# Rework of the kernel's tail: split last weight chunk, reordered up-projection units, and a new GpSimd/Vector division of the final adds

A Trainium2 kernel in raw Bass, reviewed for correctness before it was run.

## The reference

~~~python
import numpy as np
import jax
import jax.numpy as jnp
def _softmax(x, axis=-1):
    return jax.nn.softmax(x, axis=axis)
def _gelu(x):
    return jax.nn.gelu(x, approximate=True)
def _silu(x):
    return jax.nn.silu(x)
def _sigmoid(x):
    return jax.nn.sigmoid(x)
def _layernorm(x, axis=-1, eps=1e-05):
    m = jnp.mean(x, axis=axis, keepdims=True)
    v = jnp.var(x, axis=axis, keepdims=True)
    return (x - m) / jnp.sqrt(v + eps)
def _scatter_add(tgt, idx, src, axis=0):
    return tgt.at[idx].add(src)
def _segment_sum(src, seg, n):
    return jax.ops.segment_sum(src, seg, n)
kernel_name = 'mk_cond_seq_d1_seqx_r2_d9a2a7'
def setup_inputs(seed: int=0):
    np.random.seed(seed)
    _w = jnp.asarray
    def _rec_inputs():
        import jax
        import jax.numpy as jnp
        _rk = jax.random.key(seed)
        x = -0.000125 + 0.9999 * jax.random.normal(jax.random.fold_in(_rk, 1), (4, 1024, 512), jnp.float32)
        _lenS = 1024 - jax.random.randint(jax.random.fold_in(_rk, 7), (4,), 0, max(1, 1024 // 4) + 1, jnp.int32)
        _lenS2 = 1024 - jax.random.randint(jax.random.fold_in(_rk, 8), (4,), 0, max(1, 1024 // 4) + 1, jnp.int32)
        cond_256 = 0.0061147 + 1.02565 * jax.random.normal(jax.random.fold_in(_rk, 11), (4, 128), jnp.float32)
        return (x, cond_256)
    x, cond_256 = _rec_inputs()
    def _L0_cond_setup():
        import jax, jax.numpy as jnp
        import numpy as np
        DIM = 512
        BN = 128
        H = 128
        DELTA_SCALE = 0.1
        key = jax.random.key(seed)
        ks = jax.random.split(key, 10)
        B, L = (16, 1024)
        def init(k, shape, fan_in):
            bound = 1.0 / np.sqrt(fan_in)
            return jax.random.uniform(k, shape, jnp.float32, -bound, bound)
        return {'x': jax.random.normal(ks[0], (B, L, DIM), jnp.float32), 'h_lang': jax.random.normal(ks[1], (B, H), jnp.float32), 'Wd': init(ks[2], (BN, DIM), DIM), 'bd': init(ks[3], (BN,), DIM), 'Wu': init(ks[4], (DIM, BN), BN), 'bu': init(ks[5], (DIM,), BN), 'Wdd': init(ks[6], (BN * DIM, H), H), 'bdd': init(ks[7], (BN * DIM,), H), 'Wdu': init(ks[8], (DIM * BN, H), H), 'bdu': init(ks[9], (DIM * BN,), H)}
    _L0_cond_all = _L0_cond_setup()
    _L0_cond_in = {k: v for k, v in _L0_cond_all.items() if k in ('Wd', 'bd', 'Wu', 'bu', 'Wdd', 'bdd', 'Wdu', 'bdu')}
    del _L0_cond_all
    return {'x': x, 'cond_256': cond_256, 'L0_cond_Wd': _L0_cond_in['Wd'], 'L0_cond_bd': _L0_cond_in['bd'], 'L0_cond_Wu': _L0_cond_in['Wu'], 'L0_cond_bu': _L0_cond_in['bu'], 'L0_cond_Wdd': _L0_cond_in['Wdd'], 'L0_cond_bdd': _L0_cond_in['bdd'], 'L0_cond_Wdu': _L0_cond_in['Wdu'], 'L0_cond_bdu': _L0_cond_in['bdu']}
def reference(x, cond_256, L0_cond_Wd, L0_cond_bd, L0_cond_Wu, L0_cond_bu, L0_cond_Wdd, L0_cond_bdd, L0_cond_Wdu, L0_cond_bdu):
    import jax
    import jax.numpy as jnp
    def _L0_cond_ref(x, h_lang, Wd, bd, Wu, bu, Wdd, bdd, Wdu, bdu):
        import jax, jax.numpy as jnp
        import numpy as np
        DIM = 512
        BN = 128
        H = 128
        DELTA_SCALE = 0.1
        B, L, D = x.shape
        dWd = ((h_lang @ Wdd.T + bdd) * DELTA_SCALE).reshape(B, BN, D)
        dWu = ((h_lang @ Wdu.T + bdu) * DELTA_SCALE).reshape(B, D, BN)
        Wd_b = Wd + dWd
        Wu_b = Wu + dWu
        down = jax.nn.relu(jnp.einsum('bld,bnd->bln', x, Wd_b) + bd)
        up = jnp.einsum('bln,bdn->bld', down, Wu_b) + bu
        return x + up
    x = _L0_cond_ref(x, cond_256, L0_cond_Wd, L0_cond_bd, L0_cond_Wu, L0_cond_bu, L0_cond_Wdd, L0_cond_bdd, L0_cond_Wdu, L0_cond_bdu)
    return x
_drawn_inputs = setup_inputs
def setup_inputs(seed=0):
    import zlib
    import numpy as np
    out = dict(_drawn_inputs(seed))
    spreads = {}
    factors = {'L0_cond_bd': 4.991}
    for name, (base, spread) in spreads.items():
        noise = np.random.default_rng([zlib.crc32(name.encode()), seed]).standard_normal(out[name].shape)
        drawn = base * np.exp(spread * noise) if base else spread * noise
        out[name] = jnp.asarray(drawn.astype(out[name].dtype))
    for name, factor in factors.items():
        out[name] = (out[name] * factor).astype(out[name].dtype)
    return out
~~~

## The kernel before

This version passed the check below.

~~~python
from contextlib import ExitStack
import concourse.bass as bass
from concourse import mybir
P = 128
QUAD = 32
B, L, D, N, H = 4, 1024, 512, 128, 128
DELTA_SCALE = 0.1
K = 16
CHUNK_ROWS = P * K
R = H // QUAD
Q = P // QUAD
COLS = K * QUAD
SLOTS = 4
CHUNKS = D * N // CHUNK_ROWS
GROUPS = CHUNKS // SLOTS
TURN_CHUNKS = 2 * SLOTS
TURNS = CHUNKS // TURN_CHUNKS
SQ = SLOTS * Q
PART = SQ * B
PAIR = 2
TILE = 32
FILL = PAIR * (TILE + Q * B)
FILL_STEP = TILE + Q * B
ORDER = (0, 2, 1, 3)
W_RING = 4
T_RING = 4
T_RING_U = 6
C = D // P
I = L // P
UNIT_I = 2
DOWN_UNITS = B * I // UNIT_I
BATCH_UNITS = I // UNIT_I
BANK_C = 2
BANK_RING = 4
X_BANKS = DOWN_UNITS * C // BANK_C
X_PIECES = 2 * B
PIECE_UNITS = DOWN_UNITS // X_PIECES
XT_RING = 3
HALF = D // 2
QD = D // 4
HALF_I = 2
QUARTER_I = 4
HALF_UNITS = B * I // HALF_I
QUARTER_UNITS = B * I // QUARTER_I
UP_UNITS = HALF_UNITS + 2 * QUARTER_UNITS
POOL_UNITS = 18
UP_RING = 3
DOWN_AT = {t: 1 + 3 * (t // SLOTS) + t % SLOTS for t in range(19) if t % SLOTS != SLOTS - 1}
assert list(DOWN_AT.values()) == list(range(1, DOWN_UNITS))
UP_FIRST = 19
UP_COUNT = (2, 1, 2, 1, 2, 1, 2, 1, 2, 1, 3)
UP_AT = {UP_FIRST + n: list(range(sum(UP_COUNT[:n]), sum(UP_COUNT[:n + 1]))) for n in range(len(UP_COUNT))}
UP_BEFORE_LAST = 20
UP_BEFORE_TURN = 21
assert sum(UP_COUNT) == POOL_UNITS
X_LOAD_AT = {0: 0, 1: 1, 3: 2, 6: 3, 9: 4, 11: 5, 14: 6, 17: 7}
def later(count, back):
    return not isinstance(count, int) or count >= back
def hyper_adapter(nc, x, cond, Wd, bd, Wu, bu, Wdd, bdd, Wdu, bdu, out):
    fp32 = mybir.dt.float32
    ALU = mybir.AluOpType
    ACT = mybir.ActivationFunctionType
    wdd_chunks = Wdd.rearrange("(c p k) h -> c p (k h)", p=P, k=K)
    wdu_chunks = Wdu.rearrange("(c p k) h -> c p (k h)", p=P, k=K)
    x_rows = x.rearrange("b (p i) d -> b p i d", p=P)
    out_rows = out.rearrange("b (p i) d -> b p i d", p=P)
    ctx = ExitStack()
    with ctx:
        def sb(name, shape, dt=fp32):
            return ctx.enter_context(nc.sbuf_tensor(name, shape, dt))
        def pb(name, shape, dt=fp32):
            return ctx.enter_context(nc.psum_tensor(name, shape, dt))
        def sem(name):
            return ctx.enter_context(nc.semaphore(name))
        xs = sb("xs", [P, B, I, D])
        w = sb("w", [P, W_RING, K * H])
        wt = sb("wt", [P, T_RING_U, R, COLS])
        g_rows = sb("g_rows", [P, 2, COLS])
        wd_b = sb("wd_b", [P, C, B, N])
        wu_b = sb("wu_b", [P, B, D])
        down = sb("down", [P, B, I, P])
        xt = sb("xt", [P, XT_RING, C, UNIT_I * P])
        up_s = sb("up_s", [P, UP_RING, 2 * HALF])
        base_d = sb("base_d", [P, D])
        fold = sb("fold", [P, PART])
        base_u = sb("base_u", [P, D])
        st = sb("st", [P, R, FILL])
        ident = sb("ident", [P, P])
        bu_all = sb("bu_all", [P, D])
        bd_col = sb("bd_col", [P, 1])
        h32 = sb("h32", [P, R, B])
        cond_rows = xt[0:B, 0, 0, 0:H].rearrange("b (r i) -> b r i", i=QUAD)
        cond_rep = xt[0:B, 0, 1:3, :].rearrange("b c (r q i) -> b (c r) q i", q=Q, i=QUAD)
        nat = [down[:, b, 0:C, :] for b in range(B)]
        bdd_nat = nat[1].rearrange("p c n -> p (c n)")
        wu_nat, bdu_nat = nat[2], nat[3]
        acc = [pb(f"acc{n}", [P, COLS]) for n in range(2)]
        gt = pb("gt", [P, C, P])
        dn = pb("dn", [P, UNIT_I * P])
        bank = [pb(f"bank{n}", [P, HALF_I * HALF]) for n in range(BANK_RING)]
        cond_loaded = sem("cond_loaded")
        base_d_loaded = sem("base_d_loaded")
        base_u_loaded = sem("base_u_loaded")
        w_loaded = [sem(f"w_loaded{n}") for n in range(W_RING)]
        x_loaded = [sem(f"x_loaded{h}") for h in range(X_PIECES)]
        ident_zeroed = sem("ident_zeroed")
        ident_ready = sem("ident_ready")
        st_zeroed = sem("st_zeroed")
        cond_spread = sem("cond_spread")
        cond_turned = sem("cond_turned")
        h_copied = sem("h_copied")
        st_ready = sem("st_ready")
        base_d_summed = sem("base_d_summed")
        base_u_summed = sem("base_u_summed")
        fold_ready = sem("fold_ready")
        base_turned = sem("base_turned")
        base_ready = sem("base_ready")
        wt_ready = sem("wt_ready")
        pair_summed = sem("pair_summed")
        g_ready = sem("g_ready")
        g_turned = sem("g_turned")
        part1_added = sem("part1_added")
        group_ready = sem("group_ready")
        group_added = sem("group_added")
        x_turned = sem("x_turned")
        x_copied = sem("x_copied")
        down_summed = sem("down_summed")
        down_ready = sem("down_ready")
        bu_added = sem("bu_added")
        up_summed = sem("up_summed")
        up_copied = sem("up_copied")
        pool_final = sem("pool_final")
        dve_final = sem("dve_final")
        out_stored = sem("out_stored")
        block = ctx.enter_context(nc.Block())
        def unit_at(v):
            if v < HALF_UNITS:
                i0 = v % (I // HALF_I) * HALF_I
                return v // (I // HALF_I), slice(i0, i0 + HALF_I), slice(0, HALF)
            quarter, v = 2 + (v - HALF_UNITS) // QUARTER_UNITS, (v - HALF_UNITS) % QUARTER_UNITS
            i0 = v % (I // QUARTER_I) * QUARTER_I
            return v // (I // QUARTER_I), slice(i0, i0 + QUARTER_I), slice(quarter * QD, (quarter + 1) * QD)
        def unit_x(v):
            b, rows, cols = unit_at(v)
            return xs[:, b, rows, cols]
        def unit_sums(v, bank_or_copy):
            b, rows, cols = unit_at(v)
            return bank_or_copy.rearrange("p (i d) -> p i d", d=cols.stop - cols.start)
        @block.sync
        def _(sp):
            def load_chunk(c, chunk, slot):
                if later(c, W_RING):
                    sp.wait_ge(wt_ready, c - W_RING + 1)
                sp.dma_start(w[:, slot, :], chunk).then_inc(w_loaded[slot], 16)
            def load_x(h):
                i = slice(h % 2 * I // 2, (h % 2 + 1) * I // 2)
                sp.dma_start(xs[:, h // 2, i], x_rows[h // 2, :, i]).then_inc(x_loaded[h], 16)
            def turn(it):
                for u in range(TURN_CHUNKS):
                    c = TURN_CHUNKS * it + u
                    load_chunk(c, wdd_chunks[TURN_CHUNKS * it + u // SLOTS * SLOTS + ORDER[u % SLOTS]],
                               u % W_RING)
                    if u == 1 and isinstance(it, int):
                        load_base_d()
                    if u == 3 and isinstance(it, int):
                        load_base_u()
            def load_base_d():
                sp.dma_start(base_d[:], Wd).then_inc(base_d_loaded, 16)
                sp.dma_start(bdd_nat, bdd.rearrange("(n d) -> n d", d=D)).then_inc(base_d_loaded, 16)
            def load_base_u():
                sp.dma_start(wu_nat, Wu.rearrange("(d c) n -> d c n", c=C)).then_inc(base_u_loaded, 16)
                sp.dma_start(bdu_nat, bdu.rearrange("(d c n) -> d c n", c=C, n=N)).then_inc(base_u_loaded, 16)
                sp.dma_start(bu_all[:], bu.rearrange("(o d) -> o d", o=1).to_broadcast([P, D])
                             ).then_inc(base_u_loaded, 16)
                sp.dma_start(bd_col[:], bd.rearrange("(p o) -> p o", o=1)).then_inc(base_u_loaded, 16)
            sp.dma_start(cond_rows, cond.rearrange("b (r i) -> b r i", i=QUAD)).then_inc(cond_loaded, 16)
            turn(0)
            with sp.Fori(1, TURNS) as it:
                turn(it)
            for t in range(CHUNKS):
                if t in X_LOAD_AT:
                    load_x(X_LOAD_AT[t])
                load_chunk(CHUNKS + t, wdu_chunks[t // SLOTS * SLOTS + ORDER[t % SLOTS]], t % W_RING)
            stores = 0
            for b in range(B):
                sp.wait_ge(pool_final, (b + 1) * I // HALF_I)
                sp.dma_start(out_rows[b, :, :, 0:HALF], xs[:, b, :, 0:HALF]).then_inc(out_stored, 16)
                stores += 1
            sp.wait_ge(pool_final, POOL_UNITS)
            for v in range(UP_UNITS - QUARTER_UNITS, UP_UNITS):
                sp.wait_ge(dve_final, v - POOL_UNITS + 1)
                b, rows, _ = unit_at(v)
                sp.dma_start(out_rows[b, :, rows, HALF:D], xs[:, b, rows, HALF:D]).then_inc(out_stored, 16)
                stores += 1
            sp.wait_ge(out_stored, 16 * stores)
        @block.vector
        def _(dve):
            dve.wait_ge(cond_loaded, 16)
            nc.vector.tensor_copy(cond_rep, cond_rows.unsqueeze(2).to_broadcast([B, R, Q, QUAD])
                                  ).then_inc(cond_spread, 1)
            dve.wait_ge(cond_turned, 1)
            nc.vector.tensor_copy(h32[:], gt[:, 0, 0:R * B].rearrange("p (r b) -> p r b", b=B)
                                  ).then_inc(h_copied, 1)
            dve.wait_ge(h_copied, 1)
            dve.wait_ge(st_zeroed, 1)
            for q in range(Q):
                rows = slice(QUAD * q, QUAD * (q + 1))
                place = st[rows].rearrange("p r (s z) -> p r s z", z=FILL_STEP)[:, :, :, q * B:(q + 1) * B]
                nc.vector.tensor_copy(place, h32[rows].unsqueeze(2).to_broadcast([QUAD, R, PAIR, B])
                                      ).then_inc(st_ready, 1)
            def transpose(slot, tslot, loaded, summed):
                dve.wait_ge(w_loaded[slot], loaded)
                if summed is not None:
                    dve.wait_ge(pair_summed, summed)
                nc.vector.transpose(wt[:, tslot].rearrange("p r (k j) -> p k r j", j=QUAD),
                                    w[:, slot, :].rearrange("p (k r h) -> p k r h", r=R, h=QUAD)
                                    ).then_inc(wt_ready, 1)
            def add_up_group(g):
                n = g - GROUPS
                d = slice(n * D // GROUPS, (n + 1) * D // GROUPS)
                total = wu_b[:, :, d].rearrange("p b (s c) -> p c s b", c=C)
                base = base_u[:, d].rearrange("p (s c) -> p c s", c=C)
                parts = gt[:].rearrange("p c (a s b) -> p c a s b", s=SQ, b=B)
                dve.wait_ge(g_turned, g + 1)
                nc.vector.tensor_tensor(total, parts[:, :, 1], base.unsqueeze(3).to_broadcast([P, C, SQ, B]),
                                        ALU.add).then_inc(part1_added, 1)
                dve.wait_ge(part1_added, n + 1)
                nc.vector.tensor_tensor(total, parts[:, :, 0], total, ALU.add).then_inc(group_added, 1)
            def turn(it):
                for u in range(TURN_CHUNKS):
                    c = TURN_CHUNKS * it + u
                    transpose(u % W_RING, u % T_RING, 16 * (2 * it + u // W_RING + 1),
                              SLOTS * it + u // PAIR - 1 if later(c, T_RING) else None)
                    if u == 3 and isinstance(it, int):
                        dve.wait_ge(ident_ready, 1)
                        nc.vector.tensor_tensor(fold[:], ident[:, 0:PART], ident[:, PART:P], ALU.add
                                                ).then_inc(fold_ready, 1)
                        dve.wait_ge(base_d_loaded, 16 * 2)
                        nc.vector.scalar_tensor_tensor(base_d[:], bdd_nat, DELTA_SCALE, base_d[:],
                                                       ALU.mult, ALU.add).then_inc(base_d_summed, 1)
                    if u == 5 and isinstance(it, int):
                        dve.wait_ge(base_u_loaded, 16 * 4)
                        nc.vector.scalar_tensor_tensor(wu_nat, bdu_nat, DELTA_SCALE, wu_nat,
                                                       ALU.mult, ALU.add).then_inc(base_u_summed, 1)
            turn(0)
            with dve.Fori(1, TURNS) as it:
                turn(it)
            def finish_unit(v):
                dve.wait_ge(bu_added, DOWN_UNITS)
                dve.wait_ge(up_summed, v + 1)
                nc.vector.tensor_tensor(unit_x(v), unit_sums(v, bank[v % BANK_RING][:]), unit_x(v), ALU.add
                                        ).then_inc(dve_final, 1)
            dve.wait_ge(base_ready, 1)
            for t in range(CHUNKS):
                c, pair = CHUNKS + t, t // PAIR
                ring = T_RING_U // PAIR
                summed = CHUNKS // PAIR + (pair - ring + 1 if pair >= ring else pair - 1)
                transpose(t % W_RING, t % T_RING_U, 16 * (c // W_RING + 1),
                          summed if pair < T_RING // PAIR or pair >= ring else None)
                if t % SLOTS == 2 and t > SLOTS:
                    add_up_group(c // SLOTS - 1)
            for v in range(POOL_UNITS, UP_BEFORE_TURN):
                finish_unit(v)
            add_up_group(2 * GROUPS - 1)
            for v in range(UP_BEFORE_TURN, UP_UNITS):
                finish_unit(v)
        @block.scalar
        def _(act):
            def copy_group(g, n):
                act.wait_ge(pair_summed, PAIR * (g + 1))
                if later(g, 2):
                    act.wait_ge(g_turned, g - 1)
                nc.scalar.activation(g_rows[:, n].rearrange("p (j k) -> p j k", k=K),
                                     acc[n][:].rearrange("p (k j) -> p j k", k=K),
                                     ACT.Copy, scale=DELTA_SCALE).then_inc(g_ready, 1)
            def store_group(g):
                act.wait_ge(g_turned, g + 1)
                nc.scalar.activation(wd_b[:, :, :, bass.ds(g * SQ, SQ)].rearrange("p c b s -> p c s b"),
                                     gt[:, :, 0:PART].rearrange("p c (s b) -> p c s b", b=B), ACT.Copy
                                     ).then_inc(group_ready, 1)
            def turn(it):
                for n in range(2):
                    if n == 1 or not isinstance(it, int):
                        copy_group(2 * it + n - 1, 1 - n)
                        store_group(2 * it + n - 1)
                    if n == 1 and isinstance(it, int):
                        act.wait_ge(base_turned, 1)
                        nc.scalar.activation(base_u[:].rearrange("n (d c) -> n c d", c=C),
                                             bank[1][:].rearrange("n (c d) -> n c d", c=C), ACT.Copy
                                             ).then_inc(base_ready, 1)
            turn(0)
            with act.Fori(1, TURNS) as it:
                turn(it)
            def copy_x(m):
                j, c0 = m // 2, m % 2 * BANK_C
                act.wait_ge(x_turned, m + 1)
                if j >= XT_RING:
                    act.wait_ge(down_summed, j - XT_RING + 1)
                nc.scalar.activation(xt[:, j % XT_RING, c0:c0 + BANK_C, :],
                                     bank[m % BANK_RING][:].rearrange("p (c l) -> p c l", c=BANK_C),
                                     ACT.Copy).then_inc(x_copied, 1)
            def copy_down(j):
                act.wait_ge(down_summed, j + 1)
                b, i0 = j // BATCH_UNITS, j % BATCH_UNITS * UNIT_I
                nc.scalar.activation(down[:, b, i0:i0 + UNIT_I, :],
                                     dn[:].rearrange("p (i l) -> p i l", i=UNIT_I),
                                     ACT.Relu, bias=bd_col[:]).then_inc(down_ready, 1)
            def copy_up(v):
                act.wait_ge(up_summed, v + 1)
                if v >= UP_RING:
                    act.wait_ge(pool_final, v - UP_RING + 1)
                nc.scalar.activation(up_s[:, v % UP_RING], bank[v % BANK_RING][:], ACT.Copy
                                     ).then_inc(up_copied, 1)
            def copy_x_unit(j):
                copy_x(2 * j)
                copy_x(2 * j + 1)
            copy_group(GROUPS - 1, (GROUPS - 1) % 2)
            copy_x_unit(0)
            store_group(GROUPS - 1)
            copy_x_unit(1)
            act.wait_ge(base_u_loaded, 16 * 4)
            copy_down(0)
            for t in range(CHUNKS):
                if t % SLOTS == 2:
                    g = (CHUNKS + t) // SLOTS
                    copy_group(g, g % 2)
                if t in DOWN_AT:
                    if DOWN_AT[t] + 1 < DOWN_UNITS:
                        copy_x_unit(DOWN_AT[t] + 1)
                    copy_down(DOWN_AT[t])
                for v in UP_AT.get(t, ()):
                    copy_up(v)
        @block.gpsimd
        def _(pool):
            nc.gpsimd.memset(ident[:], 0.0).then_inc(ident_zeroed, 1)
            pool.wait_ge(ident_zeroed, 1)
            nc.gpsimd.affine_select(out=ident[:], in_=ident[:], compare_op=ALU.not_equal, fill=1.0,
                                    base=0, pattern=[[-1, P]], channel_multiplier=1
                                    ).then_inc(ident_ready, 1)
            nc.gpsimd.memset(st[:], 0.0).then_inc(st_zeroed, 1)
            pool.wait_ge(base_u_loaded, 16 * 4)
            bu_pair = bu_all[:].unsqueeze(1).to_broadcast([P, UNIT_I, D])
            for j in range(DOWN_UNITS):
                b, i0 = j // BATCH_UNITS, j % BATCH_UNITS * UNIT_I
                pool.wait_ge(x_turned, 2 * (j + 1))
                nc.gpsimd.tensor_tensor(xs[:, b, i0:i0 + UNIT_I], xs[:, b, i0:i0 + UNIT_I], bu_pair, ALU.add
                                        ).then_inc(bu_added, 1)
            for v in range(POOL_UNITS):
                pool.wait_ge(bu_added, DOWN_UNITS)
                pool.wait_ge(up_copied, v + 1)
                nc.gpsimd.tensor_tensor(unit_x(v), unit_sums(v, up_s[:, v % UP_RING]), unit_x(v), ALU.add
                                        ).then_inc(pool_final, 1)
        @block.tensor
        def _(pe):
            pe.wait_ge(cond_spread, 1)
            pe.wait_ge(ident_ready, 1)
            for r in range(R):
                last = nc.tensor.transpose(gt[:, 0, r * B:(r + 1) * B],
                                           cond_rep[:, r].rearrange("b q i -> b (q i)"), ident[0:B, 0:B])
            last.then_inc(cond_turned, 1)
            def sum_pair(c, low, slot, a):
                pe.wait_ge(wt_ready, c + PAIR)
                for r in range(R):
                    for h in range(PAIR):
                        place = 2 * (r % 2) + h
                        last = nc.tensor.matmul(a[TILE * place:TILE * (place + 1)],
                                                st[:, r, low * TILE:(low + 1) * TILE], wt[:, slot + h, r],
                                                start=low == 0 and r < 2, stop=low == 1 and r >= 2)
                last.then_inc(pair_summed, 1)
            def turn_down_group(g, n):
                pe.wait_ge(g_ready, g + 1)
                if later(g, 1):
                    pe.wait_ge(group_ready, g)
                for k in range(C):
                    nc.tensor.matmul(gt[:, k, 0:PART], g_rows[:, n, k * P:(k + 1) * P], fold[:],
                                     start=True, stop=False)
                    pick = ident[:, bass.ds(g * SQ, SQ)].unsqueeze(2).to_broadcast([P, SQ, B])
                    last = nc.tensor.matmul(gt[:, k, 0:PART], base_d[:, k * P:(k + 1) * P], pick,
                                            start=False, stop=True)
                last.then_inc(g_turned, 1)
            def turn_up_group(g):
                pe.wait_ge(g_ready, g + 1)
                if g == GROUPS:
                    pe.wait_ge(group_ready, GROUPS)
                else:
                    pe.wait_ge(group_added, g - GROUPS)
                for k in range(C):
                    last = nc.tensor.transpose(gt[:, k], g_rows[:, g % 2, k * P:(k + 1) * P], ident[:])
                last.then_inc(g_turned, 1)
            pe.wait_ge(st_ready, Q)
            def turn(it):
                for u in range(TURN_CHUNKS):
                    c, s, n = TURN_CHUNKS * it + u, u % SLOTS, u // SLOTS
                    if s == 0 and later(it, 1):
                        pe.wait_ge(g_ready, 2 * it + n - 1)
                    if s % PAIR == 0:
                        sum_pair(c, s // PAIR, u % T_RING, acc[n][:])
                    if u == 6 and isinstance(it, int):
                        pe.wait_ge(base_u_summed, 1)
                        for k in range(C):
                            last = nc.tensor.transpose(bank[1][:, k * P:(k + 1) * P], wu_nat[:, k], ident[:])
                        last.then_inc(base_turned, 1)
                    if u == 1 and not isinstance(it, int):
                        turn_down_group(2 * it - 1, 1)
                    if u == SLOTS + 1:
                        if isinstance(it, int):
                            pe.wait_ge(fold_ready, 1)
                            pe.wait_ge(base_d_summed, 1)
                        turn_down_group(2 * it, 0)
            turn(0)
            with pe.Fori(1, TURNS) as it:
                turn(it)
            def turn_x(m):
                j, c0 = m // 2, m % 2 * BANK_C
                b, i0 = j // BATCH_UNITS, j % BATCH_UNITS * UNIT_I
                pe.wait_ge(x_loaded[j // PIECE_UNITS], 16)
                if m < BANK_RING:
                    pe.wait_ge(base_ready, 1)
                else:
                    pe.wait_ge(x_copied, m - BANK_RING + 1)
                for n, (c, i) in enumerate((c, i) for c in range(c0, c0 + BANK_C) for i in range(UNIT_I)):
                    last = nc.tensor.transpose(bank[m % BANK_RING][:, n * P:(n + 1) * P],
                                               xs[:, b, i0 + i, c * P:(c + 1) * P], ident[:])
                last.then_inc(x_turned, 1)
            def down_unit(j):
                pe.wait_ge(group_ready, GROUPS)
                pe.wait_ge(x_copied, 2 * (j + 1))
                if j >= 1:
                    pe.wait_ge(down_ready, j)
                for c in range(C):
                    last = nc.tensor.matmul(dn[:], wd_b[:, c, j // BATCH_UNITS], xt[:, j % XT_RING, c],
                                            start=c == 0, stop=c == C - 1)
                last.then_inc(down_summed, 1)
            def turn_x_unit(j):
                turn_x(2 * j)
                turn_x(2 * j + 1)
            def up_unit(v):
                b, rows, cols = unit_at(v)
                pe.wait_ge(group_added, cols.stop * GROUPS // D)
                pe.wait_ge(down_ready, (b * I + rows.stop) // UNIT_I)
                if v < BANK_RING:
                    pe.wait_ge(x_copied, X_BANKS)
                elif v - BANK_RING < POOL_UNITS:
                    pe.wait_ge(up_copied, v - BANK_RING + 1)
                else:
                    pe.wait_ge(dve_final, v - BANK_RING - POOL_UNITS + 1)
                place = unit_sums(v, bank[v % BANK_RING][:])
                for n, i in enumerate(range(rows.start, rows.stop)):
                    last = nc.tensor.matmul(place[:, n], down[:, b, i], wu_b[:, b, cols], start=True, stop=True)
                last.then_inc(up_summed, 1)
            turn_x_unit(0)
            turn_down_group(GROUPS - 1, (GROUPS - 1) % 2)
            turn_x_unit(1)
            down_unit(0)
            for t in range(CHUNKS):
                c, s, g = CHUNKS + t, t % SLOTS, (CHUNKS + t) // SLOTS
                if t == CHUNKS - PAIR:
                    for v in range(POOL_UNITS, UP_BEFORE_LAST):
                        up_unit(v)
                if s == 0:
                    pe.wait_ge(g_ready, g - 1)
                if s % PAIR == 0:
                    sum_pair(c, s // PAIR, t % T_RING_U, acc[g % 2][:])
                if t == CHUNKS - 1:
                    for v in range(UP_BEFORE_LAST, UP_BEFORE_TURN):
                        up_unit(v)
                if s == SLOTS - 1:
                    turn_up_group(g)
                if t in DOWN_AT:
                    if DOWN_AT[t] + 1 < DOWN_UNITS:
                        turn_x_unit(DOWN_AT[t] + 1)
                    down_unit(DOWN_AT[t])
                for v in UP_AT.get(t, ()):
                    up_unit(v)
            for v in range(UP_BEFORE_TURN, UP_UNITS):
                up_unit(v)
_INS = ['x', 'cond_256', 'L0_cond_Wd', 'L0_cond_bd', 'L0_cond_Wu', 'L0_cond_bu',
        'L0_cond_Wdd', 'L0_cond_bdd', 'L0_cond_Wdu', 'L0_cond_bdu']
_OUTS = [((B, L, D), 'float32')]
def kernel(**inputs):
    import numpy as _np
    import concourse.bacc as _bacc
    from concourse import mybir as _mybir
    from concourse.bass_utils import run_bass_kernel_spmd as _run
    nc = _bacc.Bacc("TRN2", target_bir_lowering=False, num_devices=1)
    arrays, args = {}, []
    for name in _INS:
        a = _np.ascontiguousarray(inputs[name])
        arrays[f"in_{name}_dram"] = a
        args.append(nc.dram_tensor(f"in_{name}_dram", a.shape, _mybir.dt.from_np(a.dtype), kind="ExternalInput").ap())
    for i, (shape, dtype) in enumerate(_OUTS):
        dt = _mybir.dt.from_np(_np.dtype(dtype))
        args.append(nc.dram_tensor(f"out_{i}_dram", shape, dt, kind="ExternalOutput").ap())
    hyper_adapter(nc, *args)
    r = _run(nc, [arrays], core_ids=[0])
    return r.results[0]["out_0_dram"]
~~~

## The change

The change shortens the kernel's tail after the last hyper-network weight chunk arrives. That chunk is loaded, transposed and summed in two halves, so the Vector and Tensor engines start on the first half while the second is still in flight. The up-projection units get an explicit order, `UP_ORDER`. GpSimd finishes exactly the half-width units, while the Vector engine finishes the quarter-width units, arranged so that each batch's output rows can be stored early. One x load is also moved a chunk later, and the last group's PSUM copy leaves the loop and stands behind the remaining up copy.

~~~diff
--- before.py
+++ after.py
@@ -42,19 +42,22 @@
 QUARTER_I = 4
 HALF_UNITS = B * I // HALF_I
 QUARTER_UNITS = B * I // QUARTER_I
 UP_UNITS = HALF_UNITS + 2 * QUARTER_UNITS
-POOL_UNITS = 18
+POOL_UNITS = HALF_UNITS
+UP_ORDER = list(range(HALF_UNITS)) + [16, 17, 18, 19, 24, 25, 26, 27, 20, 28, 21, 29, 22, 30, 23, 31]
+assert sorted(UP_ORDER) == list(range(UP_UNITS))
 UP_RING = 3
 DOWN_AT = {t: 1 + 3 * (t // SLOTS) + t % SLOTS for t in range(19) if t % SLOTS != SLOTS - 1}
 assert list(DOWN_AT.values()) == list(range(1, DOWN_UNITS))
 UP_FIRST = 19
-UP_COUNT = (2, 1, 2, 1, 2, 1, 2, 1, 2, 1, 3)
+UP_COUNT = (2, 1, 2, 1, 2, 1, 2, 1, 2, 1)
 UP_AT = {UP_FIRST + n: list(range(sum(UP_COUNT[:n]), sum(UP_COUNT[:n + 1]))) for n in range(len(UP_COUNT))}
-UP_BEFORE_LAST = 20
-UP_BEFORE_TURN = 21
-assert sum(UP_COUNT) == POOL_UNITS
-X_LOAD_AT = {0: 0, 1: 1, 3: 2, 6: 3, 9: 4, 11: 5, 14: 6, 17: 7}
+UP_BEFORE_LAST = sum(UP_COUNT)
+UP_BEFORE_SUMS = 16
+UP_BEFORE_TURN = 18
+X_LOAD_AT = {0: 0, 2: 1, 3: 2, 6: 3, 9: 4, 11: 5, 14: 6, 17: 7}
+LAST_PARTS = 2
 def later(count, back):
     return not isinstance(count, int) or count >= back
 def hyper_adapter(nc, x, cond, Wd, bd, Wu, bu, Wdd, bdd, Wdu, bdu, out):
     fp32 = mybir.dt.float32
@@ -132,20 +135,21 @@
         pool_final = sem("pool_final")
         dve_final = sem("dve_final")
         out_stored = sem("out_stored")
         block = ctx.enter_context(nc.Block())
-        def unit_at(v):
+        def unit_at(e):
+            v = UP_ORDER[e]
             if v < HALF_UNITS:
                 i0 = v % (I // HALF_I) * HALF_I
                 return v // (I // HALF_I), slice(i0, i0 + HALF_I), slice(0, HALF)
             quarter, v = 2 + (v - HALF_UNITS) // QUARTER_UNITS, (v - HALF_UNITS) % QUARTER_UNITS
             i0 = v % (I // QUARTER_I) * QUARTER_I
             return v // (I // QUARTER_I), slice(i0, i0 + QUARTER_I), slice(quarter * QD, (quarter + 1) * QD)
-        def unit_x(v):
-            b, rows, cols = unit_at(v)
+        def unit_x(e):
+            b, rows, cols = unit_at(e)
             return xs[:, b, rows, cols]
-        def unit_sums(v, bank_or_copy):
-            b, rows, cols = unit_at(v)
+        def unit_sums(e, bank_or_copy):
+            b, rows, cols = unit_at(e)
             return bank_or_copy.rearrange("p (i d) -> p i d", d=cols.stop - cols.start)
         @block.sync
         def _(sp):
             def load_chunk(c, chunk, slot):
@@ -176,23 +180,28 @@
             sp.dma_start(cond_rows, cond.rearrange("b (r i) -> b r i", i=QUAD)).then_inc(cond_loaded, 16)
             turn(0)
             with sp.Fori(1, TURNS) as it:
                 turn(it)
-            for t in range(CHUNKS):
+            for t in range(CHUNKS - 1):
                 if t in X_LOAD_AT:
                     load_x(X_LOAD_AT[t])
                 load_chunk(CHUNKS + t, wdu_chunks[t // SLOTS * SLOTS + ORDER[t % SLOTS]], t % W_RING)
+            last_w = wdu_chunks[CHUNKS - 1].rearrange("p (a z) -> p a z", a=LAST_PARTS)
+            for a in range(LAST_PARTS):
+                sp.wait_ge(wt_ready, 2 * CHUNKS - W_RING)
+                sp.dma_start(w[:, W_RING - 1].rearrange("p (a z) -> p a z", a=LAST_PARTS)[:, a], last_w[:, a]
+                             ).then_inc(w_loaded[W_RING - 1], 16)
             stores = 0
             for b in range(B):
                 sp.wait_ge(pool_final, (b + 1) * I // HALF_I)
                 sp.dma_start(out_rows[b, :, :, 0:HALF], xs[:, b, :, 0:HALF]).then_inc(out_stored, 16)
                 stores += 1
-            sp.wait_ge(pool_final, POOL_UNITS)
-            for v in range(UP_UNITS - QUARTER_UNITS, UP_UNITS):
-                sp.wait_ge(dve_final, v - POOL_UNITS + 1)
-                b, rows, _ = unit_at(v)
-                sp.dma_start(out_rows[b, :, rows, HALF:D], xs[:, b, rows, HALF:D]).then_inc(out_stored, 16)
-                stores += 1
+            for e in range(POOL_UNITS, UP_UNITS):
+                b, rows, cols = unit_at(e)
+                if cols.stop == D:
+                    sp.wait_ge(dve_final, e - POOL_UNITS + 1)
+                    sp.dma_start(out_rows[b, :, rows, HALF:D], xs[:, b, rows, HALF:D]).then_inc(out_stored, 16)
+                    stores += 1
             sp.wait_ge(out_stored, 16 * stores)
         @block.vector
         def _(dve):
             dve.wait_ge(cond_loaded, 16)
@@ -244,27 +253,35 @@
                                                        ALU.mult, ALU.add).then_inc(base_u_summed, 1)
             turn(0)
             with dve.Fori(1, TURNS) as it:
                 turn(it)
-            def finish_unit(v):
+            def finish_unit(e):
                 dve.wait_ge(bu_added, DOWN_UNITS)
-                dve.wait_ge(up_summed, v + 1)
-                nc.vector.tensor_tensor(unit_x(v), unit_sums(v, bank[v % BANK_RING][:]), unit_x(v), ALU.add
+                dve.wait_ge(up_summed, e + 1)
+                nc.vector.tensor_tensor(unit_x(e), unit_sums(e, bank[e % BANK_RING][:]), unit_x(e), ALU.add
                                         ).then_inc(dve_final, 1)
             dve.wait_ge(base_ready, 1)
-            for t in range(CHUNKS):
+            for t in range(CHUNKS - 1):
                 c, pair = CHUNKS + t, t // PAIR
                 ring = T_RING_U // PAIR
                 summed = CHUNKS // PAIR + (pair - ring + 1 if pair >= ring else pair - 1)
                 transpose(t % W_RING, t % T_RING_U, 16 * (c // W_RING + 1),
                           summed if pair < T_RING // PAIR or pair >= ring else None)
                 if t % SLOTS == 2 and t > SLOTS:
                     add_up_group(c // SLOTS - 1)
-            for v in range(POOL_UNITS, UP_BEFORE_TURN):
-                finish_unit(v)
+            tslot = (CHUNKS - 1) % T_RING_U
+            for a in range(LAST_PARTS):
+                k = slice(a * K // LAST_PARTS, (a + 1) * K // LAST_PARTS)
+                dve.wait_ge(w_loaded[W_RING - 1], 16 * (2 * CHUNKS // W_RING + a))
+                dve.wait_ge(pair_summed, (2 * CHUNKS - T_RING_U) // PAIR)
+                nc.vector.transpose(wt[:, tslot].rearrange("p r (k j) -> p k r j", j=QUAD)[:, k],
+                                    w[:, W_RING - 1].rearrange("p (k r h) -> p k r h", r=R, h=QUAD)[:, k]
+                                    ).then_inc(wt_ready, 1)
+            for e in range(POOL_UNITS, UP_BEFORE_TURN):
+                finish_unit(e)
             add_up_group(2 * GROUPS - 1)
-            for v in range(UP_BEFORE_TURN, UP_UNITS):
-                finish_unit(v)
+            for e in range(UP_BEFORE_TURN, UP_UNITS):
+                finish_unit(e)
         @block.scalar
         def _(act):
             def copy_group(g, n):
                 act.wait_ge(pair_summed, PAIR * (g + 1))
@@ -304,13 +321,13 @@
                 b, i0 = j // BATCH_UNITS, j % BATCH_UNITS * UNIT_I
                 nc.scalar.activation(down[:, b, i0:i0 + UNIT_I, :],
                                      dn[:].rearrange("p (i l) -> p i l", i=UNIT_I),
                                      ACT.Relu, bias=bd_col[:]).then_inc(down_ready, 1)
-            def copy_up(v):
-                act.wait_ge(up_summed, v + 1)
-                if v >= UP_RING:
-                    act.wait_ge(pool_final, v - UP_RING + 1)
-                nc.scalar.activation(up_s[:, v % UP_RING], bank[v % BANK_RING][:], ACT.Copy
+            def copy_up(e):
+                act.wait_ge(up_summed, e + 1)
+                if e >= UP_RING:
+                    act.wait_ge(pool_final, e - UP_RING + 1)
+                nc.scalar.activation(up_s[:, e % UP_RING], bank[e % BANK_RING][:], ACT.Copy
                                      ).then_inc(up_copied, 1)
             def copy_x_unit(j):
                 copy_x(2 * j)
                 copy_x(2 * j + 1)
@@ -319,18 +336,21 @@
             store_group(GROUPS - 1)
             copy_x_unit(1)
             act.wait_ge(base_u_loaded, 16 * 4)
             copy_down(0)
-            for t in range(CHUNKS):
+            for t in range(CHUNKS - PAIR):
                 if t % SLOTS == 2:
                     g = (CHUNKS + t) // SLOTS
                     copy_group(g, g % 2)
                 if t in DOWN_AT:
                     if DOWN_AT[t] + 1 < DOWN_UNITS:
                         copy_x_unit(DOWN_AT[t] + 1)
                     copy_down(DOWN_AT[t])
-                for v in UP_AT.get(t, ()):
-                    copy_up(v)
+                for e in UP_AT.get(t, ()):
+                    copy_up(e)
+            for e in range(UP_BEFORE_LAST, POOL_UNITS):
+                copy_up(e)
+            copy_group(2 * GROUPS - 1, 1)
         @block.gpsimd
         def _(pool):
             nc.gpsimd.memset(ident[:], 0.0).then_inc(ident_zeroed, 1)
             pool.wait_ge(ident_zeroed, 1)
@@ -344,12 +364,12 @@
                 b, i0 = j // BATCH_UNITS, j % BATCH_UNITS * UNIT_I
                 pool.wait_ge(x_turned, 2 * (j + 1))
                 nc.gpsimd.tensor_tensor(xs[:, b, i0:i0 + UNIT_I], xs[:, b, i0:i0 + UNIT_I], bu_pair, ALU.add
                                         ).then_inc(bu_added, 1)
-            for v in range(POOL_UNITS):
+            for e in range(POOL_UNITS):
                 pool.wait_ge(bu_added, DOWN_UNITS)
-                pool.wait_ge(up_copied, v + 1)
-                nc.gpsimd.tensor_tensor(unit_x(v), unit_sums(v, up_s[:, v % UP_RING]), unit_x(v), ALU.add
+                pool.wait_ge(up_copied, e + 1)
+                nc.gpsimd.tensor_tensor(unit_x(e), unit_sums(e, up_s[:, e % UP_RING]), unit_x(e), ALU.add
                                         ).then_inc(pool_final, 1)
         @block.tensor
         def _(pe):
             pe.wait_ge(cond_spread, 1)
@@ -433,48 +453,63 @@
                 last.then_inc(down_summed, 1)
             def turn_x_unit(j):
                 turn_x(2 * j)
                 turn_x(2 * j + 1)
-            def up_unit(v):
-                b, rows, cols = unit_at(v)
+            def up_unit(e):
+                b, rows, cols = unit_at(e)
                 pe.wait_ge(group_added, cols.stop * GROUPS // D)
                 pe.wait_ge(down_ready, (b * I + rows.stop) // UNIT_I)
-                if v < BANK_RING:
+                if e < BANK_RING:
                     pe.wait_ge(x_copied, X_BANKS)
-                elif v - BANK_RING < POOL_UNITS:
-                    pe.wait_ge(up_copied, v - BANK_RING + 1)
+                elif e - BANK_RING < POOL_UNITS:
+                    pe.wait_ge(up_copied, e - BANK_RING + 1)
                 else:
-                    pe.wait_ge(dve_final, v - BANK_RING - POOL_UNITS + 1)
-                place = unit_sums(v, bank[v % BANK_RING][:])
+                    pe.wait_ge(dve_final, e - BANK_RING - POOL_UNITS + 1)
+                place = unit_sums(e, bank[e % BANK_RING][:])
                 for n, i in enumerate(range(rows.start, rows.stop)):
                     last = nc.tensor.matmul(place[:, n], down[:, b, i], wu_b[:, b, cols], start=True, stop=True)
                 last.then_inc(up_summed, 1)
+            def sum_last(h, part, ready, a):
+                pe.wait_ge(wt_ready, ready)
+                low = 1
+                for r in range(R):
+                    place = 2 * (r % 2) + h
+                    last = nc.tensor.matmul(a[TILE * place:TILE * (place + 1), part],
+                                            st[:, r, low * TILE:(low + 1) * TILE],
+                                            wt[:, (CHUNKS - PAIR + h) % T_RING_U, r, part],
+                                            start=False, stop=r >= 2)
+                return last
             turn_x_unit(0)
             turn_down_group(GROUPS - 1, (GROUPS - 1) % 2)
             turn_x_unit(1)
             down_unit(0)
-            for t in range(CHUNKS):
+            for t in range(CHUNKS - PAIR):
                 c, s, g = CHUNKS + t, t % SLOTS, (CHUNKS + t) // SLOTS
-                if t == CHUNKS - PAIR:
-                    for v in range(POOL_UNITS, UP_BEFORE_LAST):
-                        up_unit(v)
                 if s == 0:
                     pe.wait_ge(g_ready, g - 1)
                 if s % PAIR == 0:
                     sum_pair(c, s // PAIR, t % T_RING_U, acc[g % 2][:])
-                if t == CHUNKS - 1:
-                    for v in range(UP_BEFORE_LAST, UP_BEFORE_TURN):
-                        up_unit(v)
                 if s == SLOTS - 1:
                     turn_up_group(g)
                 if t in DOWN_AT:
                     if DOWN_AT[t] + 1 < DOWN_UNITS:
                         turn_x_unit(DOWN_AT[t] + 1)
                     down_unit(DOWN_AT[t])
-                for v in UP_AT.get(t, ()):
-                    up_unit(v)
-            for v in range(UP_BEFORE_TURN, UP_UNITS):
-                up_unit(v)
+                for e in UP_AT.get(t, ()):
+                    up_unit(e)
+            last_acc = acc[1][:]
+            sum_last(0, slice(0, COLS), 2 * CHUNKS - 1, last_acc)
+            for e in range(UP_BEFORE_LAST, UP_BEFORE_SUMS):
+                up_unit(e)
+            for a in range(LAST_PARTS):
+                part = slice(a * COLS // LAST_PARTS, (a + 1) * COLS // LAST_PARTS)
+                last = sum_last(1, part, 2 * CHUNKS + a, last_acc)
+            last.then_inc(pair_summed, 1)
+            for e in range(UP_BEFORE_SUMS, UP_BEFORE_TURN):
+                up_unit(e)
+            turn_up_group(2 * GROUPS - 1)
+            for e in range(UP_BEFORE_TURN, UP_UNITS):
+                up_unit(e)
 _INS = ['x', 'cond_256', 'L0_cond_Wd', 'L0_cond_bd', 'L0_cond_Wu', 'L0_cond_bu',
         'L0_cond_Wdd', 'L0_cond_bdd', 'L0_cond_Wdu', 'L0_cond_bdu']
 _OUTS = [((B, L, D), 'float32')]
 def kernel(**inputs):
~~~

## The check

The check is the build for the chip, then a run in the instruction-level simulator with its race detector on. The run must end, and the outputs must be finite and agree with the reference within bounds. The ways it can end:

A. it passes
B. a data race: two accesses to the same memory (SBUF, PSUM or DRAM) that nothing orders, a PSUM bank conflict among them
C. a semaphore race: a wait that different increments can meet, or an increment or clear that is not ordered with a wait and can change what the wait sees
D. deadlock or hang: instructions wait on each other for ever, whether the build finds the cycle, the simulator stops, or the run times out
E. NaN or inf turns up in an output or on the way
F. wrong values: finite, but they differ from the reference by more than the check allows
G. a read of memory that was never written or still holds another tile's data, or an access out of bounds
H. the build refuses the kernel: no space, an operand or instruction that the hardware rules do not allow, or a check of the builder such as low-precision accumulation
I. the chip stops the program with an error

## The review, before the run

**Least trusted: `w_loaded[W_RING - 1]` for the split chunk.**
- Slot 3 takes chunks c = 3, 7, …, 63, which is sixteen loads. The fifteen before the last leave the semaphore at 240.
- SP now issues two DMAs for c = 63, and each ends in `.then_inc(w_loaded[W_RING - 1], 16)`. Before each stands only `sp.wait_ge(wt_ready, 2 * CHUNKS - W_RING)`, which is the same value 60 both times.
- Nothing between the two waits for the first to land, so both are in flight on one semaphore.
- Vector waits `16 * (2 * CHUNKS // W_RING + a)`, which is 256 and then 272. The wait for 272 needs both DMAs. The wait for 256 needs any sixteen increments out of thirty-two.
- A transfer's increments come from up to 16 DMA engines that finish independently. The Trainium skill's "DMA: Bandwidth & Descriptors" says completion is not FIFO per issuing engine. It also says that two in-flight DMAs on one semaphore can satisfy an intermediate wait before the first has landed. Issuing both from SP is therefore no order.
- The a = 0 transpose reads `w[:, 3]` columns 0–1023 behind that ambiguous wait.
- The old code avoided this pattern. A slot was reloaded only after `wt_ready` showed that its previous load had been consumed. Each x piece has its own semaphore. `base_d_loaded`, `base_u_loaded` and `out_stored` are waited on only at their full totals.

**Transpose and sum counts: safe.**
- `wt_ready` ends at 32 + 31 + 2 = 65. PE waits 63, 64 and 65.
- `tslot` is 31 % 6 = 1. Its previous user is c = 57, in pair 28, and `(2 * CHUNKS - T_RING_U) // PAIR` = 29 covers it.
- `sum_last` reads slots 30 % 6 = 0 and 31 % 6 = 1. Halves k 0–7 and 8–15 match columns 0–255 and 256–511.
- `pair_summed` ends at 32, which `copy_group(15)` needs.

**PSUM `acc[1]`: safe by the written bits.**
- `sum_pair` at t = 28 starts all four quadrants over 512 columns. The split matmuls use `start=False` on columns already written.
- The per-half `stop` flags come before the only reader. A strict group checker could object to the second half, but this is unlikely.
- Reuse after group 13 is ordered by `g_ready >= 14`.

**Up units: safe.**
- `UP_COUNT` sums to 15, unit 15 follows `sum_last(0, …)`, 16–17 precede the last turn, and 18–31 follow it.
- `up_unit(19)` waits `up_copied >= 16`, and `up_unit(20)` waits `dve_final >= 1`. Both match the bank user four units back.
- Column needs are 4, 6 and 8 groups. Entries 16–19 are quarter 2 and need 6, so only entry 20 onward waits for the last group.

**Deadlock: none found.**
- `turn_up_group(15)` needs `g_ready >= 16` and `group_added >= 7`. ACT reaches `copy_group(15)` after `copy_up(15)`, whose sums PE issued earlier. Vector adds group 14 at t = 30, before the split transposes, from a turn PE made at t = 27.
- x piece 1 now loads at t = 2, ahead of chunk 34. PE needs it after the pair of chunks 32–33. SP passes chunk 33 on `wt_ready >= 30`, which does not depend on that x turn.

**Stores: safe.**
- `pool_final` ends at 16, and the four left-half stores wait 4, 8, 12 and 16.
- Right-half stores occur at e = 20–23, 25, 27, 29 and 31. Each is preceded in Vector order by its quarter-2 partner (24 before 25, for example).
- Twelve stores give 192 on `out_stored`.

**`xs`: safe.** GpSimd and Vector write disjoint column halves, both after `bu_added >= 16`.

**Shapes, space, numerics: safe.** The new slices stay inside existing tensors, and each half is [128, 1024] on both sides. Splitting by columns leaves each element's summation order unchanged. No new memory is read unwritten.

The remaining doubt is whether the detector treats two SP transfers as ordered. The hardware rule says they are not.

Chances: A 23%, B 6%, C 63%, D 2%, E 0.5%, F 1.5%, G 1%, H 2%, I 1%.

Forecast: C.

## The result

The version failed with a semaphore race.

~~~text
SemaphoreRace: DVE (I-455) waits for semaphore $106 w_loaded3 >= 256, which can be met by SP (I-219) (incremented it to 256) and also by SP (I-221) (incremented it to 272): on hardware the wait may pass after either.
~~~

## The repair

A later version passed the same check. Against the failing version:

~~~diff
--- before.py
+++ after.py
@@ -105,6 +105,7 @@
         base_d_loaded = sem("base_d_loaded")
         base_u_loaded = sem("base_u_loaded")
         w_loaded = [sem(f"w_loaded{n}") for n in range(W_RING)]
+        last_loaded = [sem(f"last_loaded{a}") for a in range(LAST_PARTS)]
         x_loaded = [sem(f"x_loaded{h}") for h in range(X_PIECES)]
         ident_zeroed = sem("ident_zeroed")
         ident_ready = sem("ident_ready")
@@ -189,7 +190,7 @@
             for a in range(LAST_PARTS):
                 sp.wait_ge(wt_ready, 2 * CHUNKS - W_RING)
                 sp.dma_start(w[:, W_RING - 1].rearrange("p (a z) -> p a z", a=LAST_PARTS)[:, a], last_w[:, a]
-                             ).then_inc(w_loaded[W_RING - 1], 16)
+                             ).then_inc(last_loaded[a], 16)
             stores = 0
             for b in range(B):
                 sp.wait_ge(pool_final, (b + 1) * I // HALF_I)
@@ -271,7 +272,7 @@
             tslot = (CHUNKS - 1) % T_RING_U
             for a in range(LAST_PARTS):
                 k = slice(a * K // LAST_PARTS, (a + 1) * K // LAST_PARTS)
-                dve.wait_ge(w_loaded[W_RING - 1], 16 * (2 * CHUNKS // W_RING + a))
+                dve.wait_ge(last_loaded[a], 16)
                 dve.wait_ge(pair_summed, (2 * CHUNKS - T_RING_U) // PAIR)
                 nc.vector.transpose(wt[:, tslot].rearrange("p r (k j) -> p k r j", j=QUAD)[:, k],
                                     w[:, W_RING - 1].rearrange("p (k r h) -> p k r h", r=R, h=QUAD)[:, k]
@@ -476,7 +477,7 @@
                     last = nc.tensor.matmul(a[TILE * place:TILE * (place + 1), part],
                                             st[:, r, low * TILE:(low + 1) * TILE],
                                             wt[:, (CHUNKS - PAIR + h) % T_RING_U, r, part],
-                                            start=False, stop=r >= 2)
+                                            start=False, stop=r >= 2 and part.stop == COLS)
                 return last
             turn_x_unit(0)
             turn_down_group(GROUPS - 1, (GROUPS - 1) % 2)
~~~

## Which parts matter

Each of these was run through the same check:

- only the part of the repair at lines 108 to 108 (from `x_loaded = [sem(f"x_loaded{h}") for h in range(X_PIECES)]`) of the failing version: failed with a semaphore race, as before
- only the part of the repair at lines 479 to 479 (from `start=False, stop=r >= 2)`) of the failing version: failed with a semaphore race, as before
- the repair without its part at lines 192 to 192 (from `).then_inc(w_loaded[W_RING - 1], 16)`) of the failing version: deadlocked ("DeadlockException: Deadlock detected! / simulate(): machine quiescent with 37 timeline(s) still parked — deadlock: /   core 0 I-1585: parked on DeviceAcquire { device: Engine { engine: PE, component: WAIT_STAGE }, role: OTHER, parts: DeviceParts { mask: 65535, mode: 0 } }")
- the repair without its part at lines 274 to 274 (from `dve.wait_ge(w_loaded[W_RING - 1], 16 * (2 * CHUNKS // W_RING + a))`) of the failing version: deadlocked ("DeadlockException: Deadlock detected! / simulate(): machine quiescent with 37 timeline(s) still parked — deadlock: /   core 0 I-1585: parked on DeviceAcquire { device: Engine { engine: PE, component: WAIT_STAGE }, role: OTHER, parts: DeviceParts { mask: 65535, mode: 0 } }")

## Why

**The fault.** Two transfers in flight count on one semaphore, and one reader waits for a value between them. SP's tail loop issues the two halves of the last chunk, and each ends in `.then_inc(w_loaded[W_RING - 1], 16)`. The only wait before each is `sp.wait_ge(wt_ready, 2 * CHUNKS - W_RING)`. It asks for 60 both times, so the second passes at once and nothing holds the second transfer back until the first has landed.

**The arithmetic.**
- `CHUNKS` is 65536 / 2048 = 32, so the kernel loads 64 chunks.
- Slot 3 takes chunks 3, 7, …, 63. The fifteen before the last leave `w_loaded3` at 240.
- The two halves carry it to 256 and then 272.
- Vector's split loop waits for `16 * (2 * CHUNKS // W_RING + a)`, which is 256 for a = 0 and 272 for a = 1.

No other wait on this semaphore asks for 256, since chunk 59's wait is for 240. The tool's DVE instruction is therefore the a = 0 wait. That wait should mean "columns 0–1023 are in `w[:, 3]`", but nothing ties the sixteen increments above 240 to the first half. This is the message: 256 can be met by the SP transfer that made it 256 and also by the one that made it 272. The wait for 272 needs every increment of both transfers and is not ambiguous.

Earlier loads of the slot escape this. `load_chunk` waits `wt_ready >= c - W_RING + 1`, so the slot's previous load has been waited for and transposed before the next one is issued.

**What removes it.** Three lines work together:
- `last_loaded = [sem(f"last_loaded{a}") for a in range(LAST_PARTS)]` declares one semaphore per half.
- `).then_inc(last_loaded[a], 16)` gives each half its own count.
- `dve.wait_ge(last_loaded[a], 16)` waits for that half's full count.

Each new semaphore has one transfer and one wait for its total, so only one event can meet the wait. This cures the fault: the a = 0 transpose now depends on its own data, while both halves may still overlap.

**What the part runs show.** The declaration alone fails as before, so it only enables the other two lines.

The increment and the wait must change together:
- Without the new increment, `last_loaded[0]` stays at 0 while Vector waits for 16.
- Without the new wait, `w_loaded3` stops at 240 while Vector waits for 256.

Both variants deadlocked. By the code, Vector stops before the first split transpose with `wt_ready` at 63. Later in PE's program, after `sum_last(0, …)` and the loop's remaining up unit, `sum_last(1, …)` waits for 64, which only that transpose would supply. So PE waits for Vector, and Vector waits for an increment that never comes. The message names a PE instruction as one parked place among 37. Which line it is cannot be read from the message.

**What does not bear on the race.** The line `start=False, stop=r >= 2 and part.stop == COLS)` moves the group's stop flag to the last column half. Alone, it left the semaphore race as it was.

**Not settled.** The repair without the `stop` line is not among the runs, so whether a further check would object to the old flags is open. For the race, the smallest repair the evidence points to is the other three lines, not run.

## On a chip

It could do harm. The Trainium skill's page "DMA: Bandwidth & Descriptors" says a transfer's engines finish independently, and it reports stale partitions on trn2 when two in-flight DMAs share a semaphore; here the a = 0 transpose could read partitions still holding chunk 59's weights and give finite wrong sums. This kernel was not run on a chip.

## The review in hindsight

The review was right in cause and letter. The deciding step was counting slot 3's loads to 240, then seeing that both halves are issued behind the same `wt_ready` value 60, so "The wait for 256 needs any sixteen increments out of thirty-two." It named the same two values the tool printed and separated the ambiguous wait for 256 from the sound one for 272. It also noted why the older reloads of the slot were safe, which rules out reuse of the semaphore in itself as the fault.

Its closing doubt, whether two transfers issued from SP count as ordered, is settled by the message: the checker does not treat them so.

It mentioned that a group checker might object to the per-half `stop` flags and called that unlikely. The repair changes that line, but no run shows whether it was needed, so the remark is neither confirmed nor refuted.

## What to carry to other kernels

When one transfer is split into parts that are consumed separately, check whether the parts still share a semaphore and whether any wait asks for less than the total of all increments that can be in flight. Issue from one queue does not say which part supplied the count. Give each part its own semaphore, or wait only for the full total, and change the increment and the wait together: here, moving only one of them deadlocked.
